# A change to a kernel

A Trainium2 kernel in raw Bass. Each change is traced through the code before it is run; then its result is given, and at the end why.

## The inputs

From the reference program:

~~~python
kernel_name = 'mk_sandwich_d1_jaxref_r8_a56e11'
_drawn_inputs = setup_inputs
def setup_inputs(seed: int=0):
    np.random.seed(seed)
    _w = jnp.asarray
    def _L0_attn_setup():
        import jax, jax.numpy as jnp
        import numpy as np
        DIM = 128
        BATCH = 4
        SEQ = 512
        key = jax.random.key(seed)
        ks = jax.random.split(key, 5)
        s = 1.0 / np.sqrt(DIM)
        x = jax.random.normal(ks[0], (BATCH, SEQ, DIM), dtype=jnp.float32)
        W_in = jax.random.uniform(ks[1], (DIM, DIM), jnp.float32, -s, s)
        b_in = jax.random.uniform(ks[2], (DIM,), jnp.float32, -s, s)
        W_out = jax.random.uniform(ks[3], (DIM, DIM), jnp.float32, -s, s)
        b_out = jax.random.uniform(ks[4], (DIM,), jnp.float32, -s, s)
        decay = jnp.float32(0.25)
        mix = jnp.float32(0.5)
        return {'x': x, 'W_in': W_in, 'b_in': b_in, 'W_out': W_out, 'b_out': b_out, 'decay': decay, 'mix': mix}
    _L0_attn_in = _L0_attn_setup()
    def _L0_ffn_setup():
        import jax, jax.numpy as jnp
        import numpy as np
        E = 8
        TOPK = 2
        D = 128
        F = 512
        B, S = (2, 64)
        def _gmm(x, W, expert_onehot):
            return jnp.einsum('te,td,edf->tf', expert_onehot, x, W)
        key = jax.random.key(seed)
        k1, k2, k3, k4, k5 = jax.random.split(key, 5)
        scale_d = 1.0 / np.sqrt(D)
        scale_f = 1.0 / np.sqrt(F)
        return {'inputs': jax.random.normal(k1, (B, S, D), jnp.float32), 'gate_kernel': jax.random.normal(k2, (D, E), jnp.float32) * scale_d, 'w0': jax.random.normal(k3, (E, D, F), jnp.float32) * scale_d, 'w1': jax.random.normal(k4, (E, D, F), jnp.float32) * scale_d, 'wo': jax.random.normal(k5, (E, F, D), jnp.float32) * scale_f}
    _L0_ffn_in = _L0_ffn_setup()
    _d = {'L0_attn_x': _L0_attn_in['x'], 'L0_attn_W_in': _L0_attn_in['W_in'], 'L0_attn_b_in': _L0_attn_in['b_in'], 'L0_attn_W_out': _L0_attn_in['W_out'], 'L0_attn_b_out': _L0_attn_in['b_out'], 'L0_attn_decay': _L0_attn_in['decay'], 'L0_attn_mix': _L0_attn_in['mix'], 'L0_ffn_gate_kernel': _L0_ffn_in['gate_kernel'], 'L0_ffn_w0': _L0_ffn_in['w0'], 'L0_ffn_w1': _L0_ffn_in['w1'], 'L0_ffn_wo': _L0_ffn_in['wo']}
    _x0 = _d['L0_attn_x']
    _d['L0_attn_x'] = jax.random.normal(jax.random.fold_in(jax.random.key(seed), 1), (8, 512, 128), dtype=_x0.dtype)
    del _x0
    return _d
def setup_inputs(seed=0):
    import zlib
    import numpy as np
    out = dict(_drawn_inputs(seed))
    spreads = {}
    factors = {}
    for name, (base, spread) in spreads.items():
        noise = np.random.default_rng([zlib.crc32(name.encode()), seed]).standard_normal(out[name].shape)
        drawn = base * np.exp(spread * noise) if base else spread * noise
        out[name] = jnp.asarray(drawn.astype(out[name].dtype))
    for name, factor in factors.items():
        out[name] = (out[name] * factor).astype(out[name].dtype)
    return out
~~~

## The kernel

This version passes the check below. Parts that the changes do not touch are left out, as marked.

~~~python
from contextlib import ExitStack
import concourse.bass as bass
from concourse import mybir
F32 = mybir.dt.float32
F32R = mybir.dt.float32r
BF16 = mybir.dt.bfloat16
I32 = mybir.dt.int32
U32 = mybir.dt.uint32
ALU = mybir.AluOpType
ACT = mybir.ActivationFunctionType
AX = mybir.AxisListType
P = 128
B, S, D = 8, 512, 128
E, F, K = 8, 512, 2
T = B * S
G = S // P
FC = F // P
EPS = 1e-5
REGION = T + P
ROW = D + 3
TILES = T * K // P + E - 1
SPARE = TILES - T * K // P
NO_PAIR = 2 * K * T
WCOLS = E * F
W_CHUNKS = WCOLS // D
BIAS_ROWS = 96
STEP = 8
PHASES = B - 1
EARLY_TILES = STEP * 3 // 2 - (E - 1)
FULL_TILES = STEP * (PHASES - 1)
LAST_TILES = TILES - FULL_TILES
FIRST_OLD_TILES = FULL_TILES + STEP
OLD_TILES = FULL_TILES + STEP + E - 1
CLASSES = 3
ROUNDS = range(PHASES - 1)
RING = 16
Y_SLOTS = 4
ROWS = 3
REST = 6
X_LOADS = 5
# ... lines 41 to 47 stand in the diff
                    gate_in, w0_in, w1_in, wo_in, out):
    ctx = ExitStack()
    with ctx:
        def sb(name, shape, dt=F32):
            return ctx.enter_context(nc.sbuf_tensor("sb_" + name, shape, dt))
        def sem(name):
            return ctx.enter_context(nc.semaphore(name))
        def pair(name, shape, dt=F32):
            return [sb(f"{name}{n}", shape, dt) for n in range(2)]
        expert_rows = nc.dram_tensor("expert_rows", [E * REGION + SPARE * P, ROW], F32)
        pair_rows = nc.dram_tensor("pair_rows", [T * K, D], F32)
        x = sb("x", [P, B * G, D])
        w_raw = sb("w_raw", [P, 3 * WCOLS])
        w_raw_chunks = w_raw[:].rearrange("p (c d) -> p c d", d=D)
        w_parts = sb("w_parts", [P, 2 * W_CHUNKS, 2, D], F32R)
        w_inT = sb("w_inT", [P, D])
        w_outT = sb("w_outT", [P, D])
        gate = sb("gate", [P, E])
        b_in = sb("b_in", [P, 1])
        b_rows = sb("b_rows", [BIAS_ROWS, D])
        b_part = [sb(f"b_part{n}", [BIAS_ROWS, D], BF16) for n in range(3)]
# ... lines 69 to 89 left out
        stats1, stats2, stats3 = (pair(f"stats{n}_", [P, G, 6]) for n in (1, 2, 3))
        mv1, mv2, mv3 = (pair(f"mv{n}_", [P, G, 2]) for n in (1, 2, 3))
        sd1, sd2, sd3 = (pair(f"sd{n}_", [P, G]) for n in (1, 2, 3))
        rs1, rs2, rs3 = (pair(f"rs{n}_", [P, G]) for n in (1, 2, 3))
# ... lines 94 to 97 left out
        nm1, nm3 = (pair(f"nm{n}_", [P, G]) for n in (1, 3))
# ... lines 99 to 106 left out
        top8 = pair("top8_", [P, G, 8])
        choice8 = pair("choice8_", [P, G, 8], U32)
        choice_f = pair("choice_f", [P, K, G])
        onehot = pair("onehot", [P, K, G, E], BF16)
        taken = pair("taken", [P, G + 1, E], BF16)
        rank_f = pair("rank_f", [P, G, E])
        place4 = pair("place4_", [P, K, G, E])
        place = [sb(f"place{n}", [P, K, G], I32) for n in range(ROWS)]
        count_i = pair("count_i", [P, E], I32)
# ... lines 116 to 125 left out
            ("avail_c", CLASSES * E), ("ends_c", CLASSES * E + 1)))
        clipped_c, take_c = (sb(n, [P, w]) for n, w in (
            ("clipped_c", 2 * E + 1), ("take_c", 2 * E)))
        second_class, third_class = (sb(n, [P, LAST_TILES]) for n in (
            "second_class", "third_class"))
        used = sb("used", [P, E + 1])
        avail = sb("avail", [P, E])
        ends = sb("ends", [P, E + 1])
        clipped = sb("clipped", [P, E + 1])
        take = sb("take", [P, E])
        skip = sb("skip", [P, E])
        past, past_skip = (sb(n, [P, LAST_TILES, CLASSES * E]) for n in ("past", "past_skip"))
        skipped = sb("skipped", [P, LAST_TILES])
        tile_expert = sb("tile_expert", [P, TILES])
        tile_chunk_i = sb("tile_chunk_i", [P, TILES], I32)
        tile_row_i = sb("tile_row_i", [P, TILES], I32)
        pad_start_i = sb("pad_start_i", [P, E], I32)
        taken_rows = sb("taken_rows", [P, RING, ROW])
        y_rows = [sb(f"y_rows{n}", [P, D]) for n in range(Y_SLOTS)]
        not_first = sb("not_first", [P, PAIRS])
        tanh_gap, signed = pair("tanh_gap", [P, PAIRS]), sb("signed", [P, PAIRS])
# ... lines 147 to 152 stand in the diff
        pair_cols = G * K * D
        pairs_in = [w_raw[:, 4 * F + n * pair_cols:4 * F + (n + 1) * pair_cols] for n in range(6)]
        pairs_in += [early[:, n * pair_cols:(n + 1) * pair_cols] for n in range(2)]
        def pairs_of(first, end):
            if first >= 6:
                return early[:, (first - 6) * pair_cols:(end - 6) * pair_cols]
            return w_raw[:, 4 * F + first * pair_cols:4 * F + end * pair_cols]
        def half_of_pairs(b, k):
            return pairs_in[b].rearrange("p (j k d) -> p j k d", k=K, d=D)[:, :, k, :]
        stats4 = sb("stats4", [P, B * G, 6])
        mv4 = sb("mv4", [P, B * G, 2])
        sd4, rs4, nm4 = (sb(n, [P, B * G]) for n in ("sd4", "rs4", "nm4"))
        bank = [ctx.enter_context(nc.psum_tensor(f"bank{n}", [P, 512], F32)) for n in range(8)]
        p_xeT, p_l1, p_l2, p_gatedT = bank[:4]
        p_y = bank[4:6]
        p_wT = bank[5]
        def p_first(b):
            return {1: bank[4], 2: bank[3]}.get(b, bank[6])
        def p_second(b):
            return bank[5] if b == 1 else bank[7]
        def before_in(bank_of, b):
            return max([n for n in range(b) if bank_of(n) is bank_of(b)], default=-1)
        s_x = [sem(f"x_in{n}") for n in range(X_LOADS)]
        s_small, s_bias_in = sem("small_in"), sem("bias_in")
        s_w_in = [sem("w0_in"), sem("w1_in"), sem("wo_in")]
        s_w_hi, s_w0_lo, s_w1_lo = sem("w_hi"), sem("w0_lo"), sem("w1_lo")
        s_pool_const, s_pool_step, s_const = sem("pool_const"), sem("pool_step"), sem("const")
        s_wT_ps, s_wT = sem("wT_ps"), sem("wT")
        s_apart = sem("waited_apart")
        names_a = ("stats1 mv1 sd1 rs1 xn1 xn1T_ps shifted mixed hidden_ps hidden states attn_ps "
                   "nm1 nm3 stats2 mv2 sd2 rs2 x1 nm2 stats3 mv3 sd3 rs3 xn2 "
                   "xn2T_ps xn2T gate_ps top8 choice choice_f onehot taken total "
                   "rank_ps rank place4 place count late2 late3 late_rs2 late_rs3")
        a = {n: sem("a_" + n) for n in names_a.split()}
# ... lines 187 to 192 stand in the diff
        names_c = ("xeT_ps x_hi x_lo l1_ps l2_ps silu gated gatedT_ps gatedT y_ps y not_first y_pair "
                   "tanh signed y_weight")
        c = {n: sem("c_" + n) for n in names_c.split()}
        s_rows_in = [sem(f"tile_in{n}") for n in range(RING)]
        s_y_sent = [sem(f"y_sent{n}") for n in range(Y_SLOTS)]
        names_d = "out_end m stats mv sd rs nm normed normed_here normed_end out x1"
        d = {n: sem("d_" + n) for n in names_d.split()}
        s_pairs_in = [sem(f"pairs_in{n}") for n in range(len(GROUPS))]
        s_half_in = [sem(f"half_in{n}") for n in range(2)]
        s_out = sem("out_written")
        def wait(eng, s, value):
            if value > 0:
                eng.wait_ge(s, value)
        def wait_apart(eng, s, value):
            eng.wait_ge(s, value).then_inc(s_apart, 1)
        EARLY_SENDS = 16 * K * G // 2
        def sent_by(b):
            return 16 * K * G * (b // ROWS + 1) - (EARLY_SENDS if b % ROWS == 1 else 0)
        def first_tile(p):
            return (0, EARLY_TILES)[p] if p < 2 else STEP * (p - 1)
        def tiles_of_phase(p):
            return range(first_tile(p), first_tile(p + 1) if p < PHASES else TILES)
        def w_split(n):
            size = 2 * W_CHUNKS // W_SPLITS
            return n * size, size
        def subtract_hi(eng, first, size):
            span = slice(first, first + size)
            return eng.tensor_tensor(w_parts[:, span, 1, :], w_raw_chunks[:, span],
                                     w_parts[:, span, 0, :].bitcast(F32), ALU.subtract)
        def low_span(n):
# ... lines 223 to 229 stand in the diff
            return half_of_pairs(n // G, 0)[:, n % G, :]
        def slots():
            for t in range(TILES + 5):
                yield t // STEP, t % STEP, t
        def is_tile(t):
            return 0 <= t < TILES
        def is_batch(b):
            return 0 <= b < B
        block = ctx.enter_context(nc.Block())
        @block.sync
        def _(sp):
            tokens = x_in.rearrange("b (j p) d -> p (b j) d", p=P)
            def load_x(n, first, end):
                sp.dma_start(x[:, first * G:end * G],
                             tokens[:, first * G:end * G]).then_inc(s_x[n], 16)
            def load_w(n, w):
                sp.dma_start(w_raw[:, n * WCOLS:(n + 1) * WCOLS].rearrange(
                    "p (e f) -> p e f", e=E), w.rearrange("e d f -> d e f")
                             ).then_inc(s_w_in[n], 16)
            load_x(0, 0, 1)
# ... lines 250 to 259 left out
            sp.dma_start(w_raw[:, 2 * WCOLS:].rearrange("p (e c n) -> p e c n", e=E, c=FC),
                         wo_in.rearrange("e (c p) n -> p e c n", p=P)).then_inc(s_w_in[2], 16)
            def load_tile(t):
                first = sp.value_load(tile_row_i[0:1, t:t + 1], min_val=0,
                                      max_val=E * REGION + (SPARE - 1) * P)
                sp.dma_start(taken_rows[:, t % RING, :],
                             expert_rows[bass.ds(first, P), :]).then_inc(s_rows_in[t % RING], 16)
            for p in range(PHASES + 1):
                if p == PHASES:
                    sp.wait_ge(a["count"], B)
                    for e in range(E):
                        first = sp.value_load(pad_start_i[0:1, e:e + 1], min_val=e * REGION,
                                              max_val=e * REGION + T)
                        sp.dma_start(expert_rows[bass.ds(first, P), :],
# ... lines 274 to 315 left out
            wait_sent(TILES)
# ... lines 317 to 331 left out
        def _(pool):
# ... lines 333 to 338 left out
            pool.affine_select(out=ident[:], in_=ident[:], compare_op=ALU.not_equal, fill=1.0,
                               base=0, pattern=[[-1, P]], channel_multiplier=1)
            pool.affine_select(out=before_b[:], in_=before_b[:], compare_op=ALU.is_gt, fill=0.0,
# ... lines 342 to 352 left out
            def late_power(k, late, b, mv, sd, rs):
                pool.wait_ge(a[f"mv{k}"], b + 1)
                pool.tensor_tensor(sd[:], mv[:, :, 1], eps[:].broadcast_to([P, G]),
                                   ALU.add).then_inc(a[f"late{k}"], 1)
                pool.wait_ge(a[f"late{k}"], late + 1)
                pool.tensor_tensor(rs[:], sd[:], minus_half[:].broadcast_to([P, G]),
                                   ALU.pow).then_inc(a[f"late_rs{k}"], 1)
# ... lines 360 to 368 left out
            def send_row(b, n):
                if not is_batch(b):
# ... lines 371 to 373 left out
                    wait_apart(pool, a["place"], b + 1)
                pool.indirect_dma_start(
                    expert_rows[:, :],
                    bass.IndirectOffsetOnAxis(ap=place[b % ROWS][:, k, j:j + 1], axis=0),
                    row[b % ROWS][:, j, :], None).then_inc(
                        s_early_sent if b == 1 and j < G // 2 else s_sent[b % ROWS], 16)
            def send_y(t):
                if not is_tile(t):
                    return
                slot, group = t % Y_SLOTS, t // PAIRS
                if t % PAIRS == 0:
                    wait_apart(pool, c["y_pair"], group + 1)
                wait_apart(pool, c["y"], t + 1)
                pool.indirect_dma_start(
                    pair_rows[:, :],
                    bass.IndirectOffsetOnAxis(
                        ap=y_pair[group % 2][:, t % PAIRS:t % PAIRS + 1], axis=0),
                    y_rows[slot][:], None, bounds_check=T * K - 1,
                    oob_is_err=False).then_inc(s_y_sent[slot], 16)
            def a_slot(k, s):
                b1, b2, sent = k + 4, k + 3, k + 2
# ... lines 395 to 403 stand in the diff
            def one_over_sd(g, first, end):
                pool.wait_ge(d["mv"], end)
                pool.tensor_tensor(
                    sd4[:, first * G:end * G], mv4[:, first * G:end * G, 1],
                    eps[:].broadcast_to([P, (end - first) * G]), ALU.add).then_inc(d["sd"], 1)
                pool.wait_ge(d["sd"], g + 1)
                pool.tensor_tensor(
                    rs4[:, first * G:end * G], sd4[:, first * G:end * G],
                    minus_half[:].broadcast_to([P, (end - first) * G]),
                    ALU.pow).then_inc(d["rs"], 1)
            for n in range(W_SPLITS // 2):
                pool.wait_ge(s_w_hi, n + 1)
                first, size = w_split(n)
                subtract_hi(pool, first, size // 2)
                subtract_hi(pool, first + size // 2, size // 2).then_inc(s_w0_lo, 1)
# ... lines 419 to 424 stand in the diff
                a_slot(k, s)
                send_y(t - 4)
                if t == FIRST_OLD_TILES + 9:
                    one_over_sd(0, *SD_GROUPS[0])
                elif t == FIRST_OLD_TILES + 11:
                    one_over_sd(1, *SD_GROUPS[1])
                elif t == FIRST_OLD_TILES + 13:
                    one_over_sd(2, *SD_GROUPS[2])
            one_over_sd(3, *SD_GROUPS[3])
        @block.scalar
        def _(act):
            for to, of in ((decay, decay_in), (mix, mix_in)):
                act.dma_start(to[:], of.rearrange("(o n) -> o n", o=1).broadcast_to(
                    [P, 1])).then_inc(s_small, 16)
            act.dma_start(w_in, w_in_in).then_inc(s_small, 16)
            act.dma_start(w_out, w_out_in).then_inc(s_small, 16)
            act.dma_start(b_in[:], b_in_in.rearrange("(p o) -> p o", o=1)).then_inc(s_small, 16)
            act.wait_ge(s_const, 1)
            act.activation(unused[:], eps[:], ACT.Sqrt)
            def root(k, b, mv, sd):
# ... lines 445 to 461 left out
            def shift(b):
# ... lines 463 to 465 left out
                act.activation(shifted[b % 2][:, 1:S], p_first(b)[:, 0:S - 1], ACT.Copy,
# ... lines 467 to 471 left out
            def normalise3(b, first, end):
                n, to = b % 2, row[b % ROWS]
                if first == 0:
# ... lines 475 to 478 left out
                    act.activation(to[:, :, D], token2_f[:, b * G:(b + 1) * G], ACT.Copy)
# ... lines 480 to 485 left out
            def turned(b):
                act.wait_ge(a["xn2T_ps"], b + 1)
                act.activation(xn2T[b % 2], p_second(b)[:], ACT.Copy).then_inc(a["xn2T"], 1)
            def round_w(n):
# ... lines 490 to 492 left out
                act.activation(w_parts[:, first:first + size, 0, :],
                               w_raw_chunks[:, first:first + size],
                               ACT.Copy).then_inc(s_w_hi, 1)
            def take_low(n):
                act.wait_ge(s_low_ps, n + 1)
                act.activation(w_parts[:, low_span(n), 1, :],
                               low_bank(n)[:].rearrange("p (c d) -> p c d", d=D),
                               ACT.Copy).then_inc(s_w1_lo, 1)
            def a_slot(k, s, part):
                b1, b2 = k + 4, k + 3
                if part == 0:
                    if s == 2 and is_batch(b1):
                        shift(b1)
                    elif s == 4 and is_batch(b1):
                        relu(b1)
                    elif s == 5 and is_batch(b2):
                        turned(b2)
                    elif s == 6 and is_batch(b1 + 1):
                        normalise1(b1 + 1, 1, 2)
                elif part == 1:
                    if s == 3 and is_batch(b2):
                        normalise3(b2, 0, 1)
                    elif s == 4 and is_batch(b2):
                        normalise3(b2, 3, 4)
                    elif s == 6 and is_batch(b1 + 1):
                        normalise1(b1 + 1, 2, 3)
                else:
                    if s == 3 and is_batch(b2):
                        normalise3(b2, 1, 3)
                    elif s == 5 and is_batch(b1 + 1):
                        normalise1(b1 + 1, 0, 1)
                    elif s == 6 and is_batch(b1 + 1):
                        normalise1(b1 + 1, 3, 4)
            def first_part(t):
# ... lines 527 to 532 stand in the diff
                    act.activation(silu[t % 2][:], p_l1[:], ACT.Silu).then_inc(c["silu"], 1)
            def gated_turned(t):
                if is_tile(t):
                    act.wait_ge(c["gatedT_ps"], t + 1)
                    act.activation(gatedT[t % 2][:], p_gatedT[:],
                                   ACT.Copy).then_inc(c["gatedT"], 1)
            def take_y(t):
                if is_tile(t):
                    act.wait_ge(c["y_ps"], t + 1)
                    wait(act, s_y_sent[t % Y_SLOTS], 16 * (t // Y_SLOTS))
                    group = t // PAIRS
                    if t % PAIRS == 0:
                        wait_apart(act, c["y_weight"], group + 1)
                    act.activation(y_rows[t % Y_SLOTS][:], p_y[t % 2][:, 0:D], ACT.Copy,
                                   scale=y_weight[group % 2][:, t % PAIRS:t % PAIRS + 1]
                                   ).then_inc(c["y"], 1)
            def tanh_of_gaps(t):
                if not is_tile(t) or (t % PAIRS != PAIRS - 1 and t != TILES - 1):
                    return
                first, group = t - t % PAIRS, t // PAIRS
                n, ring = t + 1 - first, first % RING
# ... lines 554 to 583 left out
            root(2, 0, mv2, sd2)
            relu(1)
            act.wait_ge(s_pool_const, 1)
            act.activation(minus_ident[:], ident[:], ACT.Copy, scale=-1.0).then_inc(s_minus, 1)
# ... lines 588 to 594 left out
            root(2, 1, mv2, sd2)
            round_w(3)
            relu(2)
            root(3, 1, mv3, sd3)
            normalise3(1, 0, G)
            round_w(4)
            turned(1)
            root(1, 3, mv1, sd1)
            root(1, 4, mv1, sd1)
            root(2, 2, mv2, sd2)
            round_w(5)
            round_w(6)
            normalise1(3, 0, G)
            round_w(7)
            take_low(0)
            shift(3)
            root(3, 2, mv3, sd3)
            normalise3(2, 0, G)
            root(1, 5, mv1, sd1)
            turned(2)
            take_low(1)
# ... lines 616 to 622 stand in the diff
                tanh_of_gaps(t)
                a_slot(k, s, 0)
                gate_curve(t - 1)
                a_slot(k, s, 1)
                gated_turned(t - 2)
                a_slot(k, s, 2)
                if t == FIRST_OLD_TILES + 11:
                    normalise4(0, 0, 0, 2)
                elif t == FIRST_OLD_TILES + 12:
                    normalise4(0, 0, 2, G)
                elif t == FIRST_OLD_TILES + 13:
                    normalise4(0, 1, 0, 2)
                elif t == FIRST_OLD_TILES + 14:
                    normalise4(0, 1, 2, G)
            normalise4(1, 2, 0, G)
            normalise4(1, 3, 0, G)
            normalise4(2, 4, 0, G)
            act.activation(unused[:], eps[:], ACT.Sqrt)
            root_last()
            normalise_last()
        @block.vector
        def _(dve):
# ... lines 645 to 687 left out
            def mean_var(k, b, mv, of):
                wait_apart(dve, a[f"stats{k}"], b + 1)
                for j in range(G):
                    last = dve.bn_aggr(mv[b % 2][:, j, :], of[b % 2][:, j, :])
                last.then_inc(a[f"mv{k}"], 1)
# ... lines 693 to 739 left out
            def sums2(b):
                wait_apart(dve, a["attn_ps"], b + 1)
                for j in range(G):
                    last = dve.bn_stats(stats2[b % 2][:, j, :],
                                        p_first(b)[:, j * D:(j + 1) * D])
                last.then_inc(a["stats2"], 1)
            def residual(b):
                inverse(2, b, ROOT2, sd2, rs2)
                for j in range(G):
                    last = dve.scalar_tensor_tensor(
                        out=x_tile(b, j), in0=p_first(b)[:, j * D:(j + 1) * D],
                        scalar=rs2[b % 2][:, j:j + 1], in1=x_tile(b, j), op0=ALU.mult,
                        op1=ALU.add)
                last.then_inc(a["x1"], 1)
                minus_mean_over_sd(nm2[:, b * G:(b + 1) * G], b, mv2, rs2).then_inc(a["nm2"], 1)
            def add_nm2(b):
# ... lines 756 to 758 left out
                dve.tensor_tensor(x[:, b * G:(b + 1) * G], x[:, b * G:(b + 1) * G],
                                  nm2[:, b * G:(b + 1) * G, None].broadcast_to([P, G, D]),
                                  ALU.add).then_inc(d["x1"], 1)
            def sums3(b):
                wait_apart(dve, a["x1"], b + 1)
# ... lines 764 to 766 left out
            def offset3(b):
                inverse(3, b, ROOT3, sd3, rs3)
# ... lines 769 to 873 left out
            def rows_skipped(p):
# ... lines 875 to 878 left out
                dve.tensor_scalar(tile_chunk_i[:, tiles.start:tiles.stop],
                                  tile_expert[:, tiles.start:tiles.stop], float(E - 1),
                                  float(FC), ALU.min, ALU.mult)
# ... lines 882 to 954 left out
            def class_rows(classes, p):
# ... lines 956 to 965 left out
                dve.tensor_scalar(tile_chunk_i[:, tiles.start:tiles.stop], experts,
                                  float(E - 1), float(FC), ALU.min, ALU.mult)
# ... lines 968 to 1003 left out
            def split_rest(first, end):
                for n in range(first, end):
                    start, size = w_split(W_SPLITS // 2 + n // 2)
                    dve.wait_ge(s_w_hi, W_SPLITS // 2 + n // 2 + 1)
                    last = subtract_hi(dve, start + n % 2 * size // 2, size // 2)
                if end == W_SPLITS:
                    last.then_inc(s_w1_lo, 1)
            def a_slot(k, s, part):
                b1, b2, p = k + 4, k + 3, k + 2
                has1, has2 = is_batch(b1), is_batch(b2)
# ... lines 1014 to 1024 left out
                        class_of_tiles(CLASSES, tiles_of_phase(p))
                    elif s == 2:
                        class_skipped(CLASSES, tiles_of_phase(p))
                        class_rows(CLASSES, p)
                    return
                if p == PHASES - 1:
                    if s == 0 and part == 0:
                        prior_bounds()
                    elif s == 1 and part == 1:
                        class_ends(2)
                    elif s == 2 and part == 0:
                        class_past(2, STEP)
                    elif s == 3 and part == 1:
                        class_of_tiles(2, tiles_of_phase(p))
                    elif s == 4 and part == 0:
                        class_skipped(2, tiles_of_phase(p))
                    elif s == 5 and part == 0:
                        class_rows(2, p)
                    elif s == 5:
                        use_prior_tiles()
                if s == 0 and part == 0:
# ... lines 1046 to 1059 stand in the diff
                    if has2:
                        mean_var(3, b2, mv3, stats3)
                    if table:
                        expert_ends(p)
                elif s == 2 and part == 0:
                    if table:
                        experts_past(p)
                elif s == 2:
                    if has1:
                        mix_rows(b1)
                elif s == 3 and part == 0:
                    if has2:
                        offset3(b2)
                elif s == 3:
                    if table:
                        experts_of_tiles(p)
                elif s == 4 and part == 0:
                    if table:
                        rows_skipped(p)
                elif s == 4:
                    if has1:
                        scan(b1)
                elif s == 5 and part == 0:
                    if table:
                        rows_of_tiles(p)
                elif s == 5:
                    if table:
                        use_tiles(p)
                elif s == 6 and part == 0:
                    if has2:
                        top(b2)
                elif s == 6:
                    if has2:
                        choose(b2)
                elif s == 7 and part == 0:
                    if has1:
                        sums2(b1)
                else:
                    if has1:
                        mean_var(2, b1, mv2, stats2)
                    if has2:
                        put(b2)
            def rest_part(t):
                if is_tile(t):
                    dve.wait_ge(c["x_hi"], t + 1)
                    dve.tensor_tensor(x_lo[t % 2][:], p_xeT[:, 0:P], x_hi[t % 2][:].bitcast(F32),
                                      ALU.subtract).then_inc(c["x_lo"], 1)
            def times_gate_curve(t):
                if is_tile(t):
                    dve.wait_ge(c["silu"], t + 1)
                    dve.wait_ge(c["l2_ps"], t + 1)
                    dve.tensor_tensor(gated[t % 2][:], p_l2[:], silu[t % 2][:],
                                      ALU.mult).then_inc(c["gated"], 1)
            def pairs_of_tiles(t):
                if not is_tile(t) or (t % PAIRS != PAIRS - 1 and t != TILES - 1):
                    return
                first, group = t - t % PAIRS, t // PAIRS
                n, ring = t + 1 - first, first % RING
                for old in range(first - 2 * PAIRS, first - PAIRS):
                    wait(dve, s_y_sent[old % Y_SLOTS], 16 * (old // Y_SLOTS + 1))
                dve.tensor_tensor(not_first[:, 0:n], taken_rows[:, ring:ring + n, D + 1],
                                  tile_expert[:, first:t + 1],
                                  ALU.not_equal).then_inc(c["not_first"], 1)
                dve.wait_ge(c["not_first"], group + 1)
                dve.tensor_tensor(y_pair[group % 2][:, 0:n], not_first[:, 0:n],
                                  taken_rows[:, ring:ring + n, D],
                                  ALU.add).then_inc(c["y_pair"], 1)
                dve.wait_ge(c["tanh"], group + 1)
                dve.scalar_tensor_tensor(
# ... lines 1129 to 1197 left out
            def start1(b):
                sums1(b)
                mean_var(1, b, mv1, stats1)
            def start2(b):
                sums2(b)
                mean_var(2, b, mv2, stats2)
            def start3(b):
                sums3(b)
                mean_var(3, b, mv3, stats3)
# ... lines 1207 to 1217 left out
            residual(0)
# ... lines 1219 to 1223 left out
            residual(1)
            top(0)
            choose(0)
            sums3(1)
            put(0)
            mean_var(3, 1, mv3, stats3)
            scan(2)
            offset3(1)
            start1(3)
            start1(4)
            start2(2)
            offset1(3)
            residual(2)
            top(1)
            choose(1)
            sums3(2)
            put(1)
            mean_var(3, 2, mv3, stats3)
            offset1(4)
            mix_rows(3)
            offset3(2)
            start1(5)
            table_start(0)
# ... lines 1247 to 1262 stand in the diff
                    table_end(1)
                elif t == 4:
                    use_tiles(1)
                    table_start(2)
                elif t == 5:
                    table_end(2)
                elif t == 6:
                    use_tiles(2)
                if k in ROUNDS:
                    a_slot(k, s, 0)
                times_gate_curve(t - 1)
                pairs_of_tiles(t)
                if k in ROUNDS:
                    a_slot(k, s, 1)
                if t == STEP - 2:
                    rest_sums(0, G)
                elif t == STEP - 1:
                    rest_sums(G, 2 * G)
                elif t == STEP:
                    rest_mean_var()
# ... lines 1283 to 1344 left out
        def _(pe):
# ... lines 1346 to 1350 left out
            def turn1(b):
                pe.wait_ge(a["xn1"], b + 1)
                wait(pe, a["x1"], before_in(p_first, b) + 1)
# ... lines 1354 to 1403 left out
                              taken[n][:, j:j + 1, :].broadcast_to([P, G - 1 - j, E]),
                              start=False, stop=False)
                pe.matmul(p_rank[:, 0:G * E], ones_b[:],
                          taken[n][:, G:G + 1, :].broadcast_to([P, G, E]), start=False,
                          stop=True).then_inc(a["rank_ps"], 1)
            def a_slot(k, s, part):
                b1, b2 = k + 4, k + 3
                if part == 0:
                    if s == 5 and is_batch(b1):
                        times_w_out(b1)
                    elif s == 7 and is_batch(b2):
                        ranks(b2)
                else:
                    if s == 1 and is_batch(b1):
                        turn1(b1)
                    elif s == 3 and is_batch(b1):
                        times_w_in(b1)
                    elif s == 4 and is_batch(b2):
                        turn2(b2)
                    elif s == 5 and is_batch(b2):
                        times_gate(b2)
# ... lines 1425 to 1430 stand in the diff
                w_hi, w_lo = (w_parts[:, bass.ds(first_chunk, FC), part, :] for part in (0, 1))
                pe.matmul(to, x_hi, w_hi, start=True, stop=False)
                pe.matmul(to, x_lo, w_hi, start=False, stop=False)
                return pe.matmul(to, x_hi, w_lo, start=False, stop=True)
            chunks = {}
            def chunk_of(t):
                if is_tile(t):
                    for p in range(PHASES + 1):
                        if t == first_tile(p):
                            pe.wait_ge(s_table, p + 1)
                    chunks[t] = pe.value_load(tile_chunk_i[0:1, t:t + 1], min_val=0,
                                              max_val=(E - 1) * FC)
            def two_layers(t):
                if not is_tile(t):
                    return
                if t == 0:
                    pe.wait_ge(s_w_hi, W_SPLITS)
                    pe.wait_ge(s_w0_lo, W_SPLITS // 2)
                n = t % 2
# ... lines 1450 to 1456 stand in the diff
            def turn_gated(t):
                if not is_tile(t):
                    return
                pe.wait_ge(c["gated"], t + 1)
                wait(pe, c["gatedT"], t)
                if t == 0:
                    pe.wait_ge(a["x1"], 3)
                for n in range(FC):
                    last = pe.transpose(p_gatedT[:, n * P:(n + 1) * P],
                                        gated[t % 2][:, n * P:(n + 1) * P], ident[:])
                last.then_inc(c["gatedT_ps"], 1)
            def last_layer(t):
                if not is_tile(t):
                    return
                if t == 0:
                    pe.wait_ge(s_w_in[2], 16)
                    pe.wait_ge(a["x1"], 2)
                elif t == 1:
                    pe.wait_ge(a["count"], 2)
                pe.wait_ge(c["gatedT"], t + 1)
                wait(pe, c["y"], t - 1)
                for n in range(FC):
                    wo = w_raw_chunks[:, bass.ds(chunks[t] + (2 * W_CHUNKS + n), 1), :]
                    last = pe.matmul(p_y[t % 2][:, 0:D], gatedT[t % 2][:, n * P:(n + 1) * P],
                                     wo.rearrange("p o d -> p (o d)"), start=(n == 0),
                                     stop=(n == FC - 1))
                last.then_inc(c["y_ps"], 1)
            def fill(bank, n):
                for _ in range(n):
                    pe.matmul(bank[:], ones_b[:], ones_b[:, None, :].broadcast_to([P, FC, P]),
                              start=True, stop=True)
            def low_part(n):
                pe.wait_ge(s_minus, 1)
                pe.wait_ge(s_w_hi, W_SPLITS // 2 + n // 2 + 1)
                pe.matmul(low_bank(n)[:], ident[:], w_raw_chunks[:, low_span(n)], start=True,
                          stop=False)
                pe.matmul(low_bank(n)[:], minus_ident[:], w_parts[:, low_span(n), 0, :],
                          start=False, stop=True).then_inc(s_low_ps, 1)
            turn_w()
            turn1(0)
            times_w_in(0)
            turn1(1)
            times_w_out(0)
            times_w_in(1)
            turn1(2)
            times_w_out(1)
            turn2(0)
            times_gate(0)
            times_w_in(2)
            ranks(0)
            times_w_out(2)
            turn2(1)
            times_gate(1)
            low_part(0)
            ranks(1)
            turn1(3)
            low_part(1)
            times_w_in(3)
            turn2(2)
# ... lines 1516 to 1522 stand in the diff
                    pe.wait_ge(c["x_lo"], t)
# ... lines 1524 to 1542 stand in the diff
        "L0_ffn_wo"]
def kernel(**inputs):
    import numpy as np
    import concourse.bacc as bacc
    from concourse import mybir as _mybir
    from concourse.bass_utils import run_bass_kernel_spmd
    nc = bacc.Bacc("TRN2", target_bir_lowering=False, num_devices=1)
    arrays, args = {}, []
    for name in _INS:
        array = np.ascontiguousarray(inputs[name]).reshape(np.shape(inputs[name]) or (1,))
        arrays["in_" + name] = array
        args.append(nc.dram_tensor("in_" + name, array.shape, _mybir.dt.from_np(array.dtype),
                                   kind="ExternalInput").ap())
    out = nc.dram_tensor("out_dram", (B, S, D), F32, kind="ExternalOutput").ap()
    sandwich_kernel(nc, *args, out)
    r = run_bass_kernel_spmd(nc, [arrays], core_ids=[0])
    return r.results[0]["out_dram"]
~~~

## The check

Each version is built for the chip and then run in the instruction-level simulator with its race detector on. The run must end, and the outputs must be finite and agree with the reference within bounds. A version can fail by a data race, a semaphore race, a deadlock, NaN or inf, wrong values, a read of memory that it has not written, or a refusal by the build. The simulator fills memory that was never written with NaN and refuses most reads of bytes that still belong to an earlier tile.

## Change 1, to the kernel above

~~~diff
--- before.py
+++ after.py
@@ -41,7 +41,8 @@
 PAIRS = 4
 ROOT2, ROOT3 = 3, 3
 W_SPLITS = 8
-LOW_BY_PE = 3
+LOW_BY_PE = 2
+FULL_TILES_W1 = 1
 GROUPS = ((0, 2), (2, 4), (4, 6), (6, 7), (7, 8))
 SD_GROUPS = ((0, 2), (2, 4), (4, 6), (6, 7), (7, 8))
 def sandwich_kernel(nc, x_in, w_in_in, b_in_in, w_out_in, b_out_in, decay_in, mix_in,
@@ -147,6 +148,7 @@
         y_weight = pair("y_weight", [P, PAIRS])
         y_pair = pair("y_pair", [P, PAIRS], I32)
         x_hi, x_lo = pair("x_hi", [P, P], F32R), pair("x_lo", [P, P], F32R)
+        x_full = pair("x_full", [P, P])
         gatedT = pair("gatedT", [P, F])
         silu = [w_raw[:, n * F:(n + 1) * F] for n in (0, 1)]
         gated = [w_raw[:, n * F:(n + 1) * F] for n in (2, 3)]
@@ -187,6 +189,7 @@
         s_sent = [sem(f"rows_sent{n}") for n in range(ROWS)]
         rest = {n: sem("rest_" + n) for n in "stats mv sd rs nm".split()}
         s_minus, s_low_ps = sem("minus_ident"), sem("w1_lo_ps")
+        s_x_full = sem("x_full")
         s_early_sent = sem("early_rows_sent")
         s_spare, s_pads = sem("spare_rows"), sem("pads")
         s_b, s_table = sem("table_step"), sem("table")
@@ -223,7 +226,7 @@
             first, size = w_split(W_SPLITS // 2 + n // 2)
             return slice(first + n % 2 * size // 2, first + (n % 2 + 1) * size // 2)
         def low_bank(n):
-            return (bank[1], bank[2], bank[0])[n]
+            return (bank[1], bank[2])[n]
         def x_tile(b, j):
             return x[:, b * G + j, :]
         def sums(n):
@@ -395,9 +398,7 @@
                 if s < G:
                     send_row(sent, K * s)
                     send_row(sent, K * s + 1)
-                if s == 0 and b2 == ROOT2:
-                    late_power(2, 0, b2, mv2[b2 % 2], sd2[b2 % 2], rs2[b2 % 2])
-                elif s == 1 and is_batch(b2) and b2 >= ROOT3:
+                if s == 1 and is_batch(b2) and b2 >= ROOT3:
                     late_power(3, b2 - ROOT3, b2, mv3[b2 % 2], sd3[b2 % 2], rs3[b2 % 2])
                 elif s == 7 and is_batch(b1) and b1 >= ROOT2:
                     late_power(2, b1 - ROOT2, b1, mv2[b1 % 2], sd2[b1 % 2], rs2[b1 % 2])
@@ -419,6 +420,7 @@
             for b in (0, 1):
                 for n in range(K * G):
                     send_row(b, n)
+            late_power(2, 0, ROOT2, mv2[ROOT2 % 2], sd2[ROOT2 % 2], rs2[ROOT2 % 2])
             for k, s, t in slots():
                 if t == STEP + 1:
                     rest_power()
@@ -527,6 +529,9 @@
                 if is_tile(t):
                     act.wait_ge(c["xeT_ps"], t + 1)
                     act.activation(x_hi[t % 2][:], p_xeT[:, 0:P], ACT.Copy).then_inc(c["x_hi"], 1)
+                    if t < FULL_TILES_W1:
+                        act.activation(x_full[t % 2][:], p_xeT[:, 0:P],
+                                       ACT.Copy).then_inc(s_x_full, 1)
             def gate_curve(t):
                 if is_tile(t):
                     act.wait_ge(c["l1_ps"], t + 1)
@@ -616,7 +621,6 @@
             relu(3)
             act.activation(unused[:], eps[:], ACT.Silu)
             normalise1(4, 0, G)
-            take_low(2)
             for k, s, t in slots():
                 first_part(t)
                 take_y(t - 4)
@@ -1046,14 +1050,11 @@
                     if table:
                         full_tiles(p)
                 elif s == 0 and k == 0:
-                    sums2(b2)
-                    mean_var(2, b2, mv2, stats2)
+                    residual(b2)
                 elif s == 0:
                     if has2:
                         residual(b2)
                 elif s == 1 and part == 0:
-                    if k == 0:
-                        residual(b2)
                     if has2:
                         sums3(b2)
                 elif s == 1:
@@ -1247,16 +1248,17 @@
             table_end(0)
             use_tiles(0)
             scan(3)
-            split_rest(LOW_BY_PE, 4)
             top(2)
             choose(2)
-            split_rest(4, 6)
+            start2(3)
             put(2)
             offset1(5)
             for k, s, t in slots():
                 rest_part(t)
                 if t == 0:
-                    split_rest(6, 8)
+                    split_rest(LOW_BY_PE, 4)
+                elif t == 1:
+                    split_rest(4, 8)
                 elif t == 2:
                     table_start(1)
                 elif t == 3:
@@ -1425,6 +1427,8 @@
             def turn_tile(t):
                 if is_tile(t):
                     pe.wait_ge(s_rows_in[t % RING], 16 * (t // RING + 1))
+                    if 0 < t <= FULL_TILES_W1:
+                        pe.wait_ge(s_x_full, t)
                     pe.transpose(p_xeT[:, 0:P], taken_rows[:, t % RING, 0:D],
                                  ident[:]).then_inc(c["xeT_ps"], 1)
             def layer(to, x_hi, x_lo, first_chunk):
@@ -1450,7 +1454,13 @@
                 wait(pe, c["silu"], t)
                 layer(p_l1[:], x_hi[n][:], x_lo[n][:], chunks[t]).then_inc(c["l1_ps"], 1)
                 wait(pe, c["gated"], t)
-                if t == 0:
+                if t < FULL_TILES_W1:
+                    pe.wait_ge(s_x_full, t + 1)
+                    pe.matmul(p_l2[:], x_full[n][:],
+                              w_raw_chunks[:, bass.ds(chunks[t] + W_CHUNKS, FC), :],
+                              start=True, stop=True).then_inc(c["l2_ps"], 1)
+                    return
+                if t == FULL_TILES_W1:
                     pe.wait_ge(s_w1_lo, 1 + LOW_BY_PE)
                 layer(p_l2[:], x_hi[n][:], x_lo[n][:],
                       chunks[t] + W_CHUNKS).then_inc(c["l2_ps"], 1)
@@ -1516,7 +1526,6 @@
             times_gate(2)
             times_w_out(3)
             ranks(2)
-            low_part(2)
             pe.wait_ge(s_w1_lo, LOW_BY_PE)
             for k, s, t in slots():
                 if is_tile(t - 1):
@@ -1524,19 +1533,12 @@
                 turn_tile(t)
                 if t == 0:
                     pe.wait_ge(a["x1"], 3)
-                    fill(p_y[0], 3)
+                    fill(p_y[0], 2)
                 two_layers(t - 1)
                 a_slot(k, s, 0)
                 chunk_of(t)
-                if t == TILES:
-                    last_layer(t - 3)
-                    turn_gated(t - 2)
-                else:
-                    turn_gated(t - 2)
-                    last_layer(t - 3)
-                if t == 1:
-                    pe.wait_ge(a["x1"], 3)
-                    fill(p_gatedT, 3)
+                turn_gated(t - 2)
+                last_layer(t - 3)
                 a_slot(k, s, 1)
 _INS = ["L0_attn_x", "L0_attn_W_in", "L0_attn_b_in", "L0_attn_W_out", "L0_attn_b_out",
         "L0_attn_decay", "L0_attn_mix", "L0_ffn_gate_kernel", "L0_ffn_w0", "L0_ffn_w1",
~~~

### Trace

1. The hunks, in order.
- `LOW_BY_PE` goes from 3 to 2; new `FULL_TILES_W1 = 1`.
- New SBUF pair `x_full`, [128,128] fp32.
- New semaphore `s_x_full`.
- `low_bank` drops `bank[0]`.
- GpSimd: `late_power(2, 0, ...)` leaves slot 0 and is issued once before the slot loop.
- ScalarE: at t=0 a second copy of `p_xeT` into `x_full[0]`, incrementing `s_x_full`; `take_low(2)` is removed.
- VectorE: `residual(3)` moves to slot 0 part 1; `start2(3)` moves before the loop; `split_rest` moves to t=0 (2..4) and t=1 (4..8).
- TensorE: `turn_tile(1)` waits on `s_x_full`; tile 0's second layer is one fp32 matmul from `w_raw_chunks`; the `s_w1_lo` wait moves to tile 1; `low_part(2)` is removed; one fill is shortened and one removed; the order at t == TILES becomes `turn_gated`, `last_layer`.

2. The count of `s_w1_lo`. `take_low(0)` and `take_low(1)` give 2. `split_rest(4, 8)` gives the third at `end == W_SPLITS`. TensorE waits for 2 before the loop and for `1 + LOW_BY_PE` = 3 at tile 1. Can the VectorE increment stand in for a `take_low` and meet the wait for 2? It is issued at t=1, behind `rest_part(1)`, which needs `x_hi` 2 and so `turn_tile(1)`. That transpose lies after TensorE's wait for 2. The value 2 therefore comes from ScalarE alone. Coverage: n = 0, 1 by TensorE, n = 2, 3 and 4..7 by VectorE, eight spans in all, chunks 32..63.

3. Is there a cycle through the wait for 3? It sits in `two_layers(1)` at TensorE slot 2. Ahead of `split_rest(4, 8)` on VectorE stand `times_gate_curve(-1)`, nothing, and `rest_part(1)`, whose `turn_tile(1)` is at slot 1. Also ahead are `a_slot(0, 0, ·)` with `residual(3)`. None of these needs TensorE slot 2. `times_gate_curve(0)` follows the split and needs `l2_ps` 1 from slot 1, which no longer depends on the low parts. The chain is acyclic.

4. `late_power(2, 0, 3, ...)` waits for `a["mv2"]` 4. `start2(3)` now supplies it before the VectorE loop, needing `attn_ps` 4 from `times_w_out(3)`, which comes before the TensorE loop. GpSimd reaches it after `send_row(0, ·)` and `send_row(1, ·)`, as before. It now precedes the sends of batch 2, which wait for `place` 3. `mv2` has no dependence on those sends. Counts: `late2` is 1 after this call, and at k=0, s=7 with b1 = 4 the call waits for 2. The sequence is unchanged. `residual(3)` picks up the result through `inverse`, whose lines are left out.

5. `start2(3)` writes `stats2[1]` and `mv2[1]`. The earlier readers are `mean_var(2, 1, ...)`, `root(2, 1, ...)` and `residual(1)`. `residual(1)` consumes the root, and VectorE's own wait for `x1` 3 in `sums3(2)`, ahead of `start2(3)`, covers both its reads. `bn_stats` reads `p_first(3)` = `bank[6]` after `attn_ps` 4, with the same wait as in its old place. Does `times_gate(2)` or `ranks(2)` use bank 6? `turn2(2)` uses `p_second(2)` = `bank[7]`; where `p_rank` and the gate output live is in lines left out.

6. `residual(3)` then `sums3(3)`. `sums3` holds `wait_apart(dve, a["x1"], b + 1)`, which is 4 and is met by the increment in `residual(3)` one part earlier. `turn1(4)` at TensorE slot 1 waits for `x1` ≥ `before_in(p_first, 4) + 1` = 4. It now arrives earlier, and the reuse of bank 6 stays closed by that line.

7. The new copy on `p_xeT` = `bank[0]`. ScalarE increments `c["x_hi"]` when the first copy completes and then runs `act.activation(x_full[0][:], p_xeT[:, 0:P], ACT.Copy)`. VectorE's `rest_part(0)` waits only for `c["x_hi"]` 1 and then reads `p_xeT[:, 0:P]`. Does anything order these two reads? `s_x_full` is waited on only by TensorE, in `turn_tile(1)` and `two_layers(0)`. VectorE never waits on it, and ScalarE does not wait on `c["x_lo"]`. Both instructions are released by the same event and read all 128 partitions of bank 0. The Trainium skill, PSUM — Partial Sum Buffer, states that any two different engines on one bank and quadrant collide, a ScalarE read with a VectorE read included, and that the readers get wrong data. In the old code `dve.wait_ge(c["x_hi"], t + 1)` kept the two readers apart. The added read falls behind that increment, so the pair is unordered: a bank conflict on bank 0 at t=0.

8. The TensorE side of the same bank. `turn_tile(1)` overwrites `p_xeT` after `c["x_lo"]` 1 and `s_x_full` 1, so both readers of tile 0 are finished. For t ≥ 2 no `x_full` copy exists. `x_full[0]` is written before `pe.wait_ge(s_x_full, 1)` releases the matmul. These orders hold.

9. The new matmul. The stationary operand is fp32 [128,128] and the moving operand is fp32 [128,4,128], chunks `chunks[0] + 32` up to at most 63, the raw `w1`. The output is 512 fp32, one bank, with `start=True, stop=True`. `last_layer` uses the same fp32 form with a register offset. The load is covered by `s_w_hi` 8, since the rounding copies read `w1`. Is raw `w1` overwritten meanwhile? `silu` and `gated` take columns 0..2047, inside `w0`, while `w1` spans 4096..8191. `pairs_in` starts at column 2048, and its loads are in lines left out. `bank[2]` was last read by `take_low(1)`, closed by the wait for `s_w1_lo` 2.

10. The late split against the aliases. `split_rest(4, 8)` reads raw chunks 48..63, columns 6144..8191. `silu[0]` is written at columns 0..511, disjoint from them. `s_w0_lo` 4 in `two_layers(0)` keeps GpSimd's reads of raw `w0` ahead of the `silu` write, through `l1_ps`.

11. The removed blocks. `low_part(2)` took a wait on `s_w_hi` 6, which `two_layers(0)` repeats at 8. The removed `fill(p_gatedT, 3)` took a wait for `x1` 3, which `turn_gated(0)` holds itself. Formerly `take_low(2)` read bank 0 before `turn_tile(0)`; bank 0 now has no earlier user in the printed lines.

12. The order at t == TILES = 71. `turn_gated(69)` waits for `gated` 70 and `gatedT` 69, and `last_layer(68)` waits for `gatedT` 69 and `y` 67. This is the order of every other slot, with the same producers, so no cycle is new.

13. Weighing. Counts, deadlock chains and operands close. One access does not: the ScalarE copy into `x_full[0]` and the VectorE subtract in `rest_part(0)` both read bank 0 with no semaphore between them. The missing order is structural and present on every schedule. The uncertainty is whether a read against a read is reported; if VectorE arrives late, the values would still be right. The forecast is a failure by a PSUM bank conflict at tile 0.

Verdict before the run: it fails with a data race (chance of passing: 27 in 100).

### Result

The version failed with a data race.

~~~text
PsumBankConflict: PSUM bank conflict (core 0): DVE READ(bank0) and the earlier Activation READ(bank0) both use PSUM bank 0, partitions 0-31, and nothing orders them: the earlier instruction is Activation instruction #78 and engine DVE is only synchronized with Activation instructions through #77.
Prior Instruction I-2005 : ACT Activation out=[dt.float32@sb_x_full0_set:[[128, 128], [1, 128]]] in=[dt.float32@bank0_set:[[512, 128], [1, 128]], 0, 1, 0] func=ActivationFunctionType.Copy  update:S[x_full]++1
Current Instruction I-3140 : DVE TensorTensor wait:S[c_x_hi]>=1 out=[dt.float32r@sb_x_lo0_set:[[128, 128], [1, 128]]] in=[dt.float32@bank0_set:[[512, 128], [1, 128]], dt.float32@sb_x_hi0_set:[[128, 128], [1, 128]]] op=AluOpType.subtract  update:S[c_x_lo]++1
~~~

## Trying a fix

Step 7 found this fault. Activation #78, the copy into `x_full0`, and the DVE subtract into `x_lo0` both read bank 0. The wait for `c_x_hi` covers Activation only through #77. The repair makes `rest_part(0)` wait for `s_x_full` as well.

~~~diff
--- before.py
+++ after.py
@@ -1104,4 +1104,6 @@
                 if is_tile(t):
                     dve.wait_ge(c["x_hi"], t + 1)
+                    if t < FULL_TILES_W1:
+                        dve.wait_ge(s_x_full, t + 1)
                     dve.tensor_tensor(x_lo[t % 2][:], p_xeT[:, 0:P], x_hi[t % 2][:].bitcast(F32),
                                       ALU.subtract).then_inc(c["x_lo"], 1)
~~~

The subtract of tile 0 now follows completion of both ScalarE reads of bank 0. ScalarE issues the second copy directly after the first with no wait between them, so the new wait closes no cycle. The count reaches 1 once and stays there. The remaining risk is a second fault behind the first, in the left-out lines around the moved `residual(3)` and `start2(3)`, or in the raw fp32 product. That risk looks moderate. Chance of passing: 82 in 100.

The patched version passed the check.

The pass confirms that the missing order was the only fault that the check finds; the patched version was not run on a chip. The patch cures the fault and keeps every hunk of the change. Issuing the `x_full` copy ahead of the `x_hi` copy looks like another place to mend, but was not tried.

## Why change 1 failed

The rule that decides the case comes from the Trainium skill, "PSUM — Partial Sum Buffer": two different engines must not access one bank and quadrant at once, a read against a read included. Before the change, the wait on `c["x_hi"]` sufficed, because the `x_hi` copy was ScalarE's only read of that bank for a tile.

A run on the chip would go wrong too when the reads overlap: the same page states that a collision raises a hardware error and that colliding readers mostly get wrong data (not run on a chip for this kernel).

The trace in hindsight. Step 7 decided it and named the pair that the message reports. The result settles the doubt of step 13: the checker reports a read against a read. Steps 4, 5 and 9 rested partly on left-out lines (`inverse`, the place of `p_rank`, the loads of `pairs_in`), and step 11 limited itself to printed users of bank 0. The patched version keeps all of these and passes, so the simulator finds no second fault there.

To carry over. When a change adds an access to a PSUM bank behind the instruction that carries the semaphore increment, a wait on that increment does not cover the new access. Check that every access by another engine to the same bank and quadrant, reads included, is ordered either before the new access or after it, directly or through other waits.
